# A change to a kernel

A Trainium2 kernel in raw Bass. Each change is traced through the code before it is run; then its result is given, and at the end why.

## The inputs

From the reference program:

~~~python
kernel_name = 'mk_perceiver_d2_seqx_r4_6d7c9e'
~~~

The reference program's inputs, by name, type and shape:

~~~text
x: float32 [1, 128, 256]
ctx_1024: float32 [1, 12544, 256]
mask_BxSxS2_ff1: float32 [1, 128, 12544]
L0_xattn_Wq: float32 [256, 256]
L0_xattn_bq: float32 [256]
L0_xattn_Wk: float32 [256, 256]
L0_xattn_bk: float32 [256]
L0_xattn_Wv: float32 [256, 256]
L0_xattn_bv: float32 [256]
L0_attn_ln1_w: float32 [256]
L0_attn_ln1_b: float32 [256]
L0_attn_q_w: float32 [64, 256]
L0_attn_q_b: float32 [64]
L0_attn_k_w: float32 [64, 256]
L0_attn_k_b: float32 [64]
L0_attn_v_w: float32 [256, 256]
L0_attn_v_b: float32 [256]
L0_attn_o_w: float32 [256, 256]
L0_attn_o_b: float32 [256]
L0_attn_ln2_w: float32 [256]
L0_attn_ln2_b: float32 [256]
L0_attn_f1_w: float32 [1024, 256]
L0_attn_f1_b: float32 [1024]
L0_attn_f2_w: float32 [256, 1024]
L0_attn_f2_b: float32 [256]
L0_ffn_w_gate: float32 [1024, 256]
L0_ffn_w_up: float32 [1024, 256]
L0_ffn_w_down: float32 [256, 1024]
L1_xattn_Wq: float32 [256, 256]
L1_xattn_bq: float32 [256]
L1_xattn_Wk: float32 [256, 256]
L1_xattn_bk: float32 [256]
L1_xattn_Wv: float32 [256, 256]
L1_xattn_bv: float32 [256]
L1_xattn_Wo: float32 [256, 256]
L1_xattn_bo: float32 [256]
L1_attn_time_decay: float32 [256]
L1_attn_time_first: float32 [256]
L1_attn_time_mix: float32 [256]
L1_attn_combined_mix: float32 [256]
L1_attn_Wk: float32 [256, 256]
L1_attn_Wv: float32 [256, 256]
L1_attn_Wr: float32 [256, 256]
L1_attn_Wo: float32 [256, 256]
L1_ffn_w1: float32 [1024, 256]
L1_ffn_conv_w: float32 [1024, 1, 3]
L1_ffn_conv_b: float32 [1024]
L1_ffn_w2: float32 [256, 1024]
~~~

## The kernel

This version passes the check below. Parts that the changes do not touch are left out, as marked.

~~~python
from contextlib import ExitStack
import concourse.bass as bass
from concourse import mybir
ALU = mybir.AluOpType
ACT = mybir.ActivationFunctionType
F32 = mybir.dt.float32
BF16 = mybir.dt.bfloat16
AX_X = mybir.AxisListType.X
P = 128
D = 256
DC = D // P
H = 16
HD = D // H
SK = 12544
TILES = 7
KB = TILES * P
NB = SK // KB
HALF = KB // 2
VW = 32
FF = 1024
FC = FF // P
# ... lines 22 to 26 left out
BLOCKS = 2 * NB
BIAS_CUT = 4 * P
PAIRS = 4
def perceiver(nc, a, out):
    with ExitStack() as ctx:
        def sb(name, shape, dt=F32):
            return ctx.enter_context(nc.sbuf_tensor(name, shape, dt))
        signals = {}
        def sig(name):
            if name not in signals:
                signals[name] = ctx.enter_context(nc.semaphore(name))
            return signals[name]
        ps_scores = ctx.enter_context(nc.psum_tensor("ps_scores", [P, 4, 512], F32))
        ps_max = ctx.enter_context(nc.psum_tensor("ps_max", [P, 2, 512], F32))
        ps_proj = ctx.enter_context(nc.psum_tensor("ps_proj", [P, 512], F32))
        ps_out = ctx.enter_context(nc.psum_tensor("ps_out", [P, 512], F32))
# ... lines 43 to 45 left out
        mask_t = [masks[:, KB * (2 + b):KB * (3 + b)] for b in range(2)]
        k_full = [sb(f"k_full{b}", [P, DC, KB]) for b in range(3)]
        k_high = [sb(f"k_high{b}", [P, DC, KB], BF16) for b in range(2)]
# ... lines 49 to 51 left out
        q_high = sb("q_high", [P, DC, 2, P], BF16)
        unread = sb("unread", [P, 2, HALF], BF16)
        tile_max = sb("tile_max", [P, H, 2])
        block_max = sb("block_max", [P, H])
        max_wide = [sb(f"max_wide{b}", [P, 4, 4, 32], BF16) for b in range(2)]
        max_rows = [sb(f"max_rows{b}", [P, 4 * P], BF16) for b in range(2)]
# ... lines 58 to 62 left out
        ident = sb("ident", [P, P])
        ident16 = sb("ident16", [P, P], BF16)
        causal = sb("causal", [P, P])
        ones = sb("ones", [P, P])
        minus16 = sb("minus16", [P, P], BF16)
        wq = [sb(f"wq{l}", [P, DC, D]) for l in range(2)]
# ... lines 69 to 77 left out
        stat = sb("stat", [P, 64])
# ... lines 79 to 91 left out
        def three(x, n=DC):
            return x.rearrange("p (c t) -> p c t", c=n)
# ... lines 94 to 102 left out
        hp, hc, hs = [three(x, FC) for x in cut(masks, [FC * (P + 2), FC * P, FC * P])]
# ... lines 104 to 117 left out
        def prob(T, half):
            return probs[:, (2 * T + half) % 4, :]
        HEADS = [[8 * c + 2 * g + z for c in range(2) for g in (2 * half, 2 * half + 1) for z in range(2)] for half in range(2)]
        def place(h):
            return 4 * (h % 8 // 2 % 2) + 2 * (h // 8) + h % 2
        def run_max(m):
# ... lines 124 to 129 stand in the diff
        EXTRA_AT = (0, 2, 3, 4)
        LAST_AT = 5
        def count_at(m, t):
            n = m % NB
            now, ahead = (0, 0, 0), (0, 0, 0)
            if n + 1 < NB:
                if t < LAST_AT:
                    now = (2 if n == 0 else int(t in EXTRA_AT), 2, 2)
                elif t == LAST_AT:
# ... lines 139 to 143 left out
        for l in range(2):
            done = {NB * l: 2 * H}
            for m in range(NB * l, NB * (l + 1)):
                for t in range(TILES):
# ... lines 148 to 156 left out
            assert all(done[m] == 2 * H for m in range(NB * l, NB * (l + 1)))
# ... lines 158 to 160 left out
        def tiles_of(u):
            return (slice(0, 2), slice(2, 4), slice(4, 5), slice(5, 7))[u]
        SUMS_AT, CHAIN_AT, ROWS_AT = 1, 5, 6
        LATE_AT = 2
        def first_bank(u):
            return (ps_scores[:, 2, :], ps_scores[:, 3, :], ps_out)[u % 3]
        def max_bank(m, j):
            return (ps_max[:, j % 2, :], ps_scores[:, j % 2, :])[j // 2 % 2 if m == 0 else 0]
        def max_reuse(m):
            return 4 if m == 0 else 2
        FIRST = [("k", 0, j, ("k_copied", j + 1)) for j in range(4)]
# ... lines 172 to 182 stand in the diff
        @block.sync
        def _(sp):
            def need(name, value):
                if value > 0:
                    sp.wait_ge(sig(name), value)
            def row(dst, name, n, said):
                sp.dma_start(dst, a[name].rearrange("(o n) -> o n", o=1).to_broadcast([P, n])).then_inc(sig(said), 16)
            def col(dst, name):
                sp.dma_start(dst, a[name]).then_inc(sig("consts"), 16)
            def load_ctx(m):
                need("v_ready", PAIRS * (m - 2))
                need("k_ready", 4 * (m - 2))
                sp.dma_start(ctx_t[m % 3][:, :, :], a["ctx_t"][:, m % NB]).then_inc(sig(f"ctx_loaded{m % 3}"), 16)
            def load_mask_n(m):
                need("max_free", 2 * H * (m - 1))
                sp.dma_start(mask_n[m % 2], a["mask_n"][:, m]).then_inc(sig(f"mask_n_loaded{m % 2}"), 16)
            def load_mask_t(m):
                need("scores_biased", TILES * (m - 1))
                need("bias_added", 2 * TILES * (m - 1))
                sp.dma_start(three(mask_t[m % 2], TILES), a["mask_t"][:, m]).then_inc(sig(f"mask_t_loaded{m % 2}"), 16)
            def load_q_weights(l):
                sp.dma_start(wq[l][:, :, :], a[f"L{l}_xattn_Wq"]).then_inc(sig(f"q_weights{l}"), 16)
# ... lines 205 to 266 left out
        def _(pool):
            def need(name, value):
                if value > 0:
                    pool.wait_ge(sig(name), value)
            nc.gpsimd.memset(ident[:, :], 0.0).then_inc(sig("pool_fill"), 1)
# ... lines 272 to 287 left out
            def bias(m, part):
# ... lines 289 to 291 left out
                nc.gpsimd.tensor_scalar(t, t, 1.0, 10000.0, ALU.subtract, ALU.mult).then_inc(sig("bias_t"), 1)
# ... lines 293 to 307 left out
            def high(m, c):
                pool.wait_ge(sig("k_copied"), 4 * m + 2 * c + 2)
                need("max_ready", 2 * H * (m - 1))
                nc.gpsimd.tensor_copy(k_high[m % 2][:, c, :], k_full[m % 3][:, c, :]).then_inc(sig("k_high"), 1)
            def add_bias(m, t):
                T = TILES * m + t
                for k in range(2):
                    pool.wait_ge(sig("scores_copied"), 2 * T + k + 1)
                    if k == 0 and t in (0, BIAS_CUT // P):
                        pool.wait_ge(sig("bias_t"), 2 * m + 1 + (t > 0))
                    p = prob(T, 1)[:, 512 * k:512 * (k + 1)].rearrange("p (h q) -> p h q", h=4)
                    nc.gpsimd.tensor_tensor(p, p, three(mask_t[m % 2], TILES)[:, t, :].unsqueeze(1).to_broadcast([P, 4, P]),
                                            ALU.add).then_inc(sig("bias_added"), 1)
            def max_change(m):
                pool.wait_ge(sig("max_chain"), 2 * m + 2)
                need("decay_ready", m - 1)
                nc.gpsimd.tensor_tensor(by_head(max_step[m % 2]), run_max(m - 1), run_max(m), ALU.subtract).then_inc(sig("max_changes"), 1)
            def decay_sums(m):
                pool.wait_ge(sig("decay_ready"), m + 1)
                need("acc_added", m)
                nc.gpsimd.tensor_tensor(acc[:, :, :], acc[:, :, :], decay[m % 2][:, :].unsqueeze(2).to_broadcast([P, H, HD + 1]),
                                        ALU.mult).then_inc(sig("acc_decayed"), 1)
            for c in range(DC):
# ... lines 331 to 344 stand in the diff
                    if l == 0 and 0 < m < NB - 1 and t in TERN_AT:
                        ternary(3 * (m - 1) + TERN_AT.index(t))
                    if t == 0 and 2 <= m + 1 < BLOCKS and m + 1 not in (NB, NB + 1):
                        high(m + 1, 1)
                    if t == 3 and m + 2 < BLOCKS and m + 2 not in (NB, NB + 1):
                        high(m + 2, 0)
# ... lines 351 to 356 left out
                if m == NB - 1:
                    for k in (NB, NB + 1):
                        for c in range(DC):
                            high(k, c)
        @block.scalar
        def _(act):
            def need(name, value):
                if value > 0:
                    act.wait_ge(sig(name), value)
# ... lines 366 to 371 stand in the diff
            def abs_sum(n):
                act.wait_ge(sig(f"tern_loaded{n}"), 16)
                act.wait_ge(sig("abs_sums"), n)
                junk = k_full[2][:, :, :].rearrange("p c k -> p (c k)").bitcast(BF16)[:, 0:2 * FF]
                nc.scalar.activation(junk, w_stage(n), ACT.Abs, accum_out=w_sum[:, n:n + 1]).then_inc(sig("abs_sums"), 1)
            def keys_out(m, j, bank=ps_proj):
                act.wait_ge(sig("k_ready"), 4 * m + j + 1)
                if j == 0:
                    need("scores_ready", 2 * TILES * (m - 2))
                    need("k_high", 2 * (m - 2))
                oc, half = j // 2, j % 2
                cols = slice(HALF * half, HALF * (half + 1))
                nc.scalar.activation(k_full[m % 3][:, oc, cols], bank[:, 0:HALF], ACT.Identity,
                                     bias=bk[m // NB][:, oc:oc + 1]).then_inc(sig("k_copied"), 1)
            def values_out(m, u, bank=ps_proj):
                act.wait_ge(sig("v_ready"), PAIRS * m + u + 1)
                at = tiles_of(u)
                need("pv_done", TILES * (m - 2) + at.stop)
                nc.scalar.copy(values[m % 2][:, at, :, 0:HD],
                               bank[:, 0:D * (at.stop - at.start)].rearrange("p (t h d) -> p t h d", h=H, d=HD)).then_inc(sig("v_copied"), 1)
            def max_out(m):
                act.wait_ge(sig("max_changes"), m + 1)
                need("acc_decayed", m - 1)
                nc.scalar.activation(decay[m % 2][:, :], max_step[m % 2][:, :], ACT.Exp).then_inc(sig("decay_ready"), 1)
            def rows_out(m, bank=ps_proj):
                act.wait_ge(sig("max_turned"), m + 1)
                need("scores_ready", 2 * TILES * (m - 1))
                nc.scalar.copy(max_rows[m % 2][:, :], bank[:, :].bitcast(BF16)[:, 0:4 * P]).then_inc(sig("max_copied"), 1)
            def sums_out(m):
# ... lines 401 to 420 stand in the diff
                if t in LENT_VALUES_AT and values_in_block(m + 1):
                    values_out(m + 1, LENT_VALUES_AT[t], ps_scores[:, 0, :])
                if t == ROWS_AT and m % NB + 1 < NB:
                    rows_out(m + 1, ps_scores[:, 0, :])
            def projected(m, t):
                if t in KEYS_AT and keys_in_block(m + 2):
                    keys_out(m + 2, KEYS_AT[t])
                if t in VALUES_AT and values_in_block(m + 1):
                    values_out(m + 1, VALUES_AT[t])
            def between_out(*units):
                for u in units:
                    what, m, j = BETWEEN[u]
                    (keys_out if what == "k" else values_out)(m, j, between_bank(u))
            for l in range(2):
                ln_root(5 * l)
                if l == 1:
                    between_out(14)
                turned(4 * l, ps_max[:, 0, 0:D], xn_t[:, :, :].rearrange("p c t -> p (c t)"))
                if l == 0:
                    keys_out(0, 0, first_bank(0))
                act.wait_ge(sig("q_turned"), l + 1)
                nc.scalar.activation(q_high[:, :, :, :].rearrange("p c z q -> p (c z q)"), ps_max[:, 1, :], ACT.Identity,
# ... lines 443 to 449 stand in the diff
                        (keys_out if what == "k" else values_out)(m, j, first_bank(u))
                    for u in range(1, 4):
                        first_out(u)
# ... lines 453 to 457 left out
                max_out(NB * l)
                rows_out(NB * l)
                for n in range(NB):
# ... lines 461 to 484 stand in the diff
                    act.wait_ge(sig("feat_min"), 1)
                    nc.scalar.activation(feat_e, feat_e, ACT.Exp).then_inc(sig("feat_exp"), 1)
                    between_out(4)
                    act.wait_ge(sig("feat_turned"), 1)
                    nc.scalar.copy(feat_t[0:FEAT, :], ps_max[0:FEAT, 0, 0:D]).then_inc(sig("feat_t_ready"), 1)
                    turned(2, ps_max[:, 0, 0:D], xn_t[:, :, :].rearrange("p c t -> p (c t)"))
                    between_out(5)
                    ln_root(3)
                    between_out(6)
                    turned(3, ps_max[:, 0, 0:D], xn_t[:, :, :].rearrange("p c t -> p (c t)"))
                    between_out(7)
                    for c in range(FC):
# ... lines 497 to 505 stand in the diff
                    nc.scalar.activation(gelu, ps_scores[:, 0:2, :].rearrange("p a n -> p (a n)"), ACT.Silu,
                                         scale=stat[:, 20:21]).then_inc(sig("silu_ready"), 1)
                    between_out(10, 11, 12, 13)
                    act.wait_ge(sig("hq_turned"), 1)
                    nc.scalar.copy(bigt.bitcast(BF16), ps_max[:, 0, :].bitcast(BF16)).then_inc(sig("hq_ready"), 1)
            turned(5, ps_max[:, 0, 0:D], xn_t[:, :, :].rearrange("p c t -> p (c t)"))
            ln_root(6)
            act.wait_ge(sig("turned"), 7)
            nc.scalar.copy(three(rt)[:, :, 1:P + 1], ps_max[:, 1, 0:D].rearrange("p (c t) -> p c t", c=DC)).then_inc(sig("turned_copied"), 1)
            act.wait_ge(sig("k_min"), 1)
            nc.scalar.activation(kk, kk, ACT.Exp).then_inc(sig("k_exp"), 1)
            act.wait_ge(sig("krv_ready"), 2)
            nc.scalar.activation(num, ps_scores[:, 2, 0:D], ACT.Exp, scale=-1.0).then_inc(sig("r_exp"), 1)
            act.wait_ge(sig("exponents"), 1)
            nc.scalar.activation(ee, dd, ACT.Exp).then_inc(sig("exps"), 1)
            ln_root(7)
            act.wait_ge(sig("gq_turned"), 1)
            nc.scalar.copy(xn_t[:, :, :].rearrange("p c t -> p (c t)").bitcast(BF16)[:, 0:D], ps_max[:, 0, :].bitcast(BF16)[:, 0:D]).then_inc(sig("gq_ready"), 1)
# ... lines 524 to 527 left out
            for g in range(2):
                act.wait_ge(sig("conv_done"), FC // 2 * (g + 1))
                half = slice(FC // 2 * g, FC // 2 * (g + 1))
                nc.scalar.activation(hs[:, half, :], hc[:, half, :], ACT.Silu).then_inc(sig("hs_ready"), 1)
            act.wait_ge(sig("sq_turned"), 1)
            nc.scalar.copy(hqt, ps_max[:, 1, :].bitcast(BF16)).then_inc(sig("sq_ready"), 1)
        @block.vector
        def _(dve):
            links = [0]
            def link(ins):
                links[0] += 1
                ins.then_inc(sig("dve_link"), 1)
                dve.wait_ge(sig("dve_link"), links[0])
# ... lines 541 to 543 left out
            def out_(ins, name, value=1):
                ins.then_inc(sig(name), 1)
                dve.wait_ge(sig(name), value)
            def need(name, value):
                if value > 0:
                    dve.wait_ge(sig(name), value)
            v = nc.vector
            def ln(k, src, dst, then):
                link(v.bn_stats(stat[:, 0:6], src))
                v.bn_aggr(stat[:, 6:8], stat[:, 0:6]).then_inc(sig("ln_var"), 1)
# ... lines 554 to 560 left out
            def quant(src, width, dst, wn, at):
# ... lines 562 to 564 left out
                link(v.tensor_scalar(stat[:, 15:16], stat[:, 14:15], 127.0, None, ALU.mult))
                for n, w in enumerate(wn):
                    note(v.tensor_scalar(stat[:, at + n:at + n + 1], stat[:, 13:14], 1.0 / 127.0, w_inv[:, w:w + 1], ALU.mult, ALU.mult))
                link(v.tensor_scalar(tmp_big(width), src, stat[:, 15:16], ROUND, ALU.mult, ALU.add))
# ... lines 569 to 572 left out
            def maximum(m, j):
                c, half, zz, g = max_of(j)
                h, J = 8 * c + 2 * g + zz, 2 * H * m + j
                if j == 0:
                    need("max_chain", 2 * m)
                dve.wait_ge(sig("max_ready"), J + 1)
                if m < NB:
                    if j % 8 == 0 and j < 16:
                        dve.wait_ge(sig(f"mask_n_loaded{m % 2}"), m // 2 * 16 + 16)
                    need("max_free", J - 1)
                    ins = v.tensor_tensor_reduce(unread[:, j % 2, :], max_bank(m, j)[:, 0:HALF], mask_n[m % 2][:, HALF * half:HALF * (half + 1)],
                                                 1.0, -3e38, ALU.add, ALU.max, tile_max[:, h, half:half + 1])
# ... lines 585 to 590 stand in the diff
                ins = v.tensor_reduce(block_max[:, :], tile_max[:, :, :], AX_X, ALU.max)
                if m < NB:
                    link(ins)
                    ins = v.tensor_scalar(block_max[:, :], block_max[:, :], 1 / MASK_SCALE, -1 / MASK_SCALE, ALU.mult, ALU.add)
# ... lines 595 to 598 left out
                need("max_turned", m - 1)
                need("max_changes", m)
                v.tensor_tensor(run_max(m), by_head(block_max), run_max(m - 1), ALU.max).then_inc(c, 1)
                dve.wait_ge(c, 2 * m + 2)
            def weight_scales(sums, cols, ready):
# ... lines 604 to 606 left out
                out_(v.tensor_copy(w_inv[:, cols], w_mean[:, cols]), "w_scaled", 1 + cols.start // 3)
            def late_sums():
                for n in (3, 4):
                    dve.wait_ge(sig(f"tern_loaded{n}"), 16)
                    v.tensor_reduce(w_sum[:, n:n + 1], w_stage(n), AX_X, ALU.add, apply_absolute_value=True).then_inc(sig("late_sums"), 1)
# ... lines 612 to 616 left out
            def add_sums(m):
                dve.wait_ge(sig("acc_decayed"), m + 1)
                dve.wait_ge(sig("sums_turned"), m + 1)
                v.tensor_tensor(acc[:, :, :], acc[:, :, :], ps_proj[:, :].rearrange("p (h w) -> p h w", h=H)[:, :, 0:HD + 1],
                                ALU.add).then_inc(sig("acc_added"), 1)
            def bias_first(m, t):
                T = TILES * m + t
                if t in (0, BIAS_CUT // P):
                    dve.wait_ge(sig("bias_t"), 2 * m + 1 + (t > 0))
                dve.wait_ge(sig("scores_ready"), 2 * T + 1)
                need("pv_done", T - 1)
                v.tensor_tensor(prob(T, 0).rearrange("p (h q) -> p h q", h=8),
# ... lines 629 to 635 stand in the diff
            hd = lambda t: t.rearrange("p (h d) -> p h d", h=H)
            for l in range(2):
                x_in = xs[l]
                ln(5 * l, x_in[:, :], xn[:, :], ("xn_ready", l + 1))
# ... lines 640 to 642 left out
                link(v.tensor_tensor(qf, ps_proj[:, 0:D], bq[l][:, :], ALU.add))
                qz5 = qz.rearrange("p (y e z d) -> p y e z d", y=2, z=2, d=HD)
                for zz in range(2):
                    v.tensor_scalar(qz5[:, zz, :, zz, :], qf.rearrange("p (e z d) -> p e z d", z=2, d=HD)[:, :, zz, :],
# ... lines 647 to 654 stand in the diff
                    weight_scales(ps_out[:, 0:3], slice(0, 3), "w_sums")
                for n in range(NB):
                    m = NB * l + n
                    for t in range(TILES):
# ... lines 659 to 665 stand in the diff
                        if m == BLOCKS - 1 and t == SUMS_AT:
                            late_sums()
                        if m == BLOCKS - 1 and t == LATE_AT:
                            weight_scales(ps_proj[:, 0:2], slice(3, 5), "late_w_sums")
                            late_ternary(3)
                            late_ternary(4)
                        for k, j in behind_weighing:
                            maximum(k, j)
                        if t == CHAIN_AT and n + 1 < NB:
                            chain(m + 1)
                        for k, j in ahead:
                            maximum(k, j)
# ... lines 678 to 680 left out
                link(v.tensor_tensor(hd(probs[:, 1, 0:D]), acc[:, :, 0:HD], rden[:, :].unsqueeze(2).to_broadcast([P, H, HD]), ALU.mult))
# ... lines 682 to 742 left out
            for c in range(DC):
# ... lines 744 to 746 left out
                ins = v.scalar_tensor_tensor(out=xm3[:, c, :], in0=(before, after)[c], scalar=c_mix[:, c:c + 1], in1=xm3[:, c, :],
# ... lines 748 to 796 left out
            for c in range(FC):
                ins = v.scalar_tensor_tensor(out=hc[:, c, :], in0=hp[:, c, 2:P + 2], scalar=conv_w[:, c, 2:3], in1=hc[:, c, :],
# ... lines 799 to 806 left out
        def _(pe):
            mm, tr = nc.tensor.matmul, nc.tensor.transpose
            def need(name, value):
                if value > 0:
                    pe.wait_ge(sig(name), value)
# ... lines 812 to 819 left out
            def values_in(m, u, bank=ps_proj):
# ... lines 821 to 824 left out
                for t in range(at.start, at.stop):
                    for c in range(DC):
                        last = mm(bank[:, D * (t - at.start):D * (t - at.start + 1)], ctx_t[m % 3][:, c, P * t:P * (t + 1)], wv[l][:, c, :],
                                  start=(c == 0), stop=(c == DC - 1))
                last.then_inc(sig("v_ready"), 1)
            def keys_in(m, j, bank=ps_proj):
                l, oc, half = m // NB, j // 2, j % 2
# ... lines 832 to 834 left out
                for c in range(DC):
                    last = mm(bank[:, 0:HALF], wk[l][:, c, P * oc:P * (oc + 1)], ctx_t[m % 3][:, c, HALF * half:HALF * (half + 1)],
                              start=(c == 0), stop=(c == DC - 1))
                last.then_inc(sig("k_ready"), 1)
            def maximum(m, j):
                c, half, zz, g = max_of(j)
                rows, J = slice(32 * g, 32 * (g + 1)), 2 * H * m + j
                if j % H == 0:
                    pe.wait_ge(sig("k_high"), 2 * m + c + 1)
# ... lines 844 to 869 stand in the diff
            def weigh(m, t):
                T = TILES * m + t
                if t == 0:
                    pe.wait_ge(sig("v_copied"), PAIRS * m + PAIRS)
                    need("sums_copied", m)
                    if m == 0:
                        pe.wait_ge(sig("w_scaled"), 1)
                for half in range(2):
                    pe.wait_ge(sig(f"exp_done{half}"), T + 1)
                    for j, h in enumerate(HEADS[half]):
                        g, c, o = h % 4, h // 4, place(h)
                        last = mm(ps_out[VW * g:VW * (g + 1), P * c:P * (c + 1)], values[m % 2][:, t, h, :],
                                  prob(T, half)[:, P * o:P * (o + 1)], start=(t == 0 and half == 0 and j < 4), stop=(t == TILES - 1),
                                  skip_group_check=True)
                last.then_inc(sig("pv_done"), 1)
            def turn_sums(m):
                pe.wait_ge(sig("sums_copied"), m + 1)
                for c in range(4):
                    last = tr(ps_proj[:, P * c:P * (c + 1)], out_t[:, P * c:P * (c + 1)], ident[:, :])
                last.then_inc(sig("sums_turned"), 1)
            def turn_max(m, bank=ps_proj):
                pe.wait_ge(sig("max_chain"), 2 * m + 2)
                for r in range(4):
                    last = tr(bank[:, :].bitcast(BF16)[:, P * r:P * (r + 1)], max_wide[m % 2][:, r, :, :].rearrange("p g w -> p (g w)"), ident16[:, :])
                last.then_inc(sig("max_turned"), 1)
            read_by = [None]
            def proj_free(then):
                if read_by[0]:
# ... lines 898 to 904 stand in the diff
                    values_in(m + 1, LENT_VALUES_AT[t], lent(m, t))
                if t == ROWS_AT and m % NB + 1 < NB:
                    turn_max(m + 1, lent(m, t))
                if t in KEYS_AT and keys_in_block(m + 2):
                    proj_free(("k_copied", 4 * (m + 2) + KEYS_AT[t] + 1))
                    keys_in(m + 2, KEYS_AT[t])
                if t in VALUES_AT and values_in_block(m + 1):
                    proj_free(("v_copied", PAIRS * (m + 1) + VALUES_AT[t] + 1))
                    values_in(m + 1, VALUES_AT[t])
# ... lines 914 to 925 stand in the diff
                turn(xn, ps_max[:, 0, :]).then_inc(sig("turned"), 1)
                pe.wait_ge(sig(f"q_weights{l}"), 32)
                pe.wait_ge(sig("turned_copied"), 4 * l + 1)
                project(ps_proj[:, 0:D], wq[l]).then_inc(sig("q_ready"), 1)
                if l == 0:
                    keys_in(0, 0, first_bank(0))
                pe.wait_ge(sig("qz_ready"), 2 * (l + 1))
                if l == 1:
                    between_read(14)
                for zz in range(2):
# ... lines 936 to 943 stand in the diff
                        if u > 2:
                            pe.wait_ge(sig(FIRST[u - 3][3][0]), FIRST[u - 3][3][1])
# ... lines 946 to 958 stand in the diff
                    pe.wait_ge(sig("k_copied"), 8)
                    pe.wait_ge(sig("abs_sums"), 3)
                    mm(ps_out[:, 0:3], ones[:, :], w_sum[:, 0:3], start=True, stop=True).then_inc(sig("w_sums"), 1)
                for n in range(NB):
                    m = NB * l + n
                    for t in range(TILES):
                        scores(m, t)
                        behind_scores, behind_weighing, ahead = MAXIMA[m, t]
                        for k, j in behind_scores:
                            maximum(k, j)
# ... lines 969 to 973 left out
                        elif n > 0:
                            weigh(m - 1, TILES - 1)
                        for k, j in behind_weighing:
                            maximum(k, j)
                        if m == BLOCKS - 1 and t == LATE_AT:
                            proj_free(("w_scaled", 2))
                            pe.wait_ge(sig("late_sums"), 2)
                            mm(ps_proj[:, 0:2], ones[:, :], w_sum[:, 3:5], start=True, stop=True).then_inc(sig("late_w_sums"), 1)
# ... lines 982 to 990 left out
                if l == 0:
                    pe.wait_ge(sig("mid_weights"), 16 * 9)
                    pe.wait_ge(sig("ln1_applied"), 1)
                    turn(xn, ps_max[:, 0, :]).then_inc(sig("turned"), 1)
                    pe.wait_ge(sig("turned_copied"), 2)
                    project(ps_proj[:, 0:QKV], w_qkv).then_inc(sig("qkv_ready"), 1)
# ... lines 997 to 1002 left out
                    mm(ps_proj[:, 0:P], feat_t[0:FEAT, P:2 * P], feat_t[0:FEAT, 0:P], start=True, stop=True).then_inc(sig("att_ready"), 1)
                    pe.wait_ge(sig("att_masked"), 1)
                    pe.wait_ge(sig("v_one"), 1)
                    mm(ps_proj[:, 0:D + 1], att, vone[:, 0:D + 1], start=True, stop=True).then_inc(sig("num_ready"), 1)
                    between_in(5)
                    pe.wait_ge(sig("lin_ready"), 1)
                    turn(tmp, ps_max[:, 0, :]).then_inc(sig("turned"), 1)
                    pe.wait_ge(sig("turned_copied"), 3)
                    project(ps_proj[:, 0:D], w_o).then_inc(sig("o_ready"), 1)
                    between_in(6, 7)
                    pe.wait_ge(sig("ln2_applied"), 1)
                    turn(xn, ps_max[:, 0, :]).then_inc(sig("turned"), 1)
# ... lines 1015 to 1027 left out
                    for c in range(DC):
                        last = tr(ps_max[:, 0, :].bitcast(BF16)[:, P * c:P * (c + 1)], xq[:, P * c:P * (c + 1)], ident16[:, :])
# ... lines 1030 to 1033 left out
                    for n in range(2):
                        for half in range(2):
                            for k in range(DC):
                                last = mm(ps_scores[:, 2 * n + half, :], xqt[:, P * k:P * (k + 1)],
                                          tern[n][:, FF * k + 512 * half:FF * k + 512 * (half + 1)], start=(k == 0), stop=(k == DC - 1))
                    last.then_inc(sig("gate_ready"), 1)
                    between_in(10, 11, 12, 13)
                    pe.wait_ge(sig("hq_made"), 1)
                    for c in range(FC):
                        last = tr(ps_max[:, 0, :].bitcast(BF16)[:, P * c:P * (c + 1)], xq[:, P * c:P * (c + 1)], ident16[:, :])
                    last.then_inc(sig("hq_turned"), 1)
                    pe.wait_ge(sig("hq_ready"), 1)
                    for c in range(FC):
                        last = mm(ps_proj[:, 0:D], bigt.bitcast(BF16)[:, P * c:P * (c + 1)], tern[2][:, D * c:D * (c + 1)],
# ... lines 1048 to 1059 stand in the diff
                for o in range(DC):
                    for c in range(DC):
# ... lines 1062 to 1069 stand in the diff
            last.then_inc(sig("gq_turned"), 1)
            tr(ps_proj[:, 0:P], stat[:, 24:25].to_broadcast([P, P]), ident[:, :]).then_inc(sig("step_rows"), 1)
            pe.wait_ge(sig("gq_ready"), 1)
            pe.wait_ge(sig("late_ternary"), 1)
            gqt = xn_t[:, :, :].rearrange("p c t -> p (c t)").bitcast(BF16)
            for c in range(FC):
                for k in range(DC):
# ... lines 1077 to 1086 stand in the diff
            last.then_inc(sig("sq_turned"), 1)
            pe.wait_ge(sig("sq_ready"), 1)
            pe.wait_ge(sig("late_ternary"), 2)
            for c in range(FC):
                last = mm(ps_proj[:, 0:D], hqt[:, P * c:P * (c + 1)], tern[4][:, D * c:D * (c + 1)], start=(c == 0), stop=(c == FC - 1))
            last.then_inc(sig("w2_ready"), 1)
def laid_out(inputs):
    import numpy as np
    def cols(w):
        n_out, n_in = w.shape
        return w.T.reshape(n_in // P, P, n_out).transpose(1, 0, 2)
    def by_part(v):
        return v.reshape(-1, P).T
    i = {k: np.asarray(v) for k, v in inputs.items()}
    got = {
        "x": i["x"][0],
        "ctx_t": i["ctx_1024"][0].T.reshape(DC, P, NB, KB).transpose(1, 2, 0, 3),
        "mask_n": i["mask_BxSxS2_ff1"][0].reshape(P, NB, KB),
        "mask_t": i["mask_BxSxS2_ff1"][0].reshape(P, NB, TILES, P).transpose(3, 1, 2, 0),
# ... lines 1106 to 1142 left out
~~~

## The check

Each version is built for the chip and then run in the instruction-level simulator with its race detector on. The run must end, and the outputs must be finite and agree with the reference within bounds. A version can fail by a data race, a semaphore race, a deadlock, NaN or inf, wrong values, a read of memory that it has not written, or a refusal by the build. The simulator fills memory that was never written with NaN and refuses most reads of bytes that still belong to an earlier tile. The race detector takes semaphore waits and drains, with what follows from them, as order. Queue order serves between TensorE's matmuls and transposes, except in the row-tile case below; on another engine it does not order a compute instruction's write after an earlier compute instruction's read, whatever the distance. It also counts as data races, when nothing orders them, two engines on one PSUM bank and 32-partition quadrant, reads included; two matmuls from different row tiles of one tiling mode into one bank and quadrant; and two Pool instructions in which different Q7 cores both read or both write the same 16 partitions, the cores being counted from each operand's start partition. A wait on an engine's compute instruction covers its earlier compute instructions. Most reads of SBUF or PSUM bytes last written under another tensor's name are refused, padding included.

## Change 1, to the kernel above

~~~diff
--- before.py
+++ after.py
@@ -124,6 +124,14 @@
             return max_wide[m % 2][:, :, :, 0:1].rearrange("p (c z) g o -> p c g (z o)", c=DC)
         def by_head(x):
             return x[:, :].rearrange("p (c g z) -> p c g z", c=DC, z=2)
+        def is_last(m):
+            return m % NB == NB - 1
+        def scores_in(T, half):
+            if is_last(T // TILES) and T % TILES % 2 and half == 0:
+                return ps_max[:, :, :]
+            return ps_scores[:, 2 * half:2 * half + 2, :]
+        def pair_bank(i):
+            return (ps_max[:, :, :], ps_scores[:, 0:2, :], ps_scores[:, 2:4, :])[i % 3]
         def max_of(j):
             c, half, zz, g = j // 16, j // 8 % 2, j // 4 % 2, j % 4
             return c, half, zz, g
@@ -172,11 +180,15 @@
         FIRST += [("v", 0, u, ("v_copied", u + 1)) for u in range(PAIRS)]
         FIRST += [("k", 1, j, ("k_copied", 4 + j + 1)) for j in range(4)]
         BETWEEN = [("k", NB, j) for j in range(4)] + [("k", NB + 1, j) for j in range(4)]
-        BETWEEN += [("v", NB + 1, u) for u in range(PAIRS)] + [("k", NB + 2, j) for j in range(4)]
+        BETWEEN += [("v", NB, u) for u in range(PAIRS)] + [("k", NB + 2, j) for j in range(3)]
+        BESIDE = [("k", NB + 2, 3)] + [("v", NB + 1, u) for u in range(PAIRS)]
+        BESIDE_AT = (1, 4, 7, 10, 13)
         def keys_in_block(m):
             return m < BLOCKS and m not in (NB, NB + 1, NB + 2)
         def values_in_block(m):
-            return m < BLOCKS and m != NB + 1
+            return m < BLOCKS and m not in (NB, NB + 1)
+        def beside_bank(u):
+            return (ps_out, ps_proj)[u % 2]
         def between_bank(u):
             return (ps_max[:, 1, :], ps_out)[u % 2]
         block = ctx.enter_context(nc.Block())
@@ -331,14 +343,15 @@
                 high(0, c)
             for part in range(2):
                 bias(0, part)
-            for c in range(DC):
-                high(1, c)
+            high(1, 0)
             for m in range(BLOCKS):
                 l, n = divmod(m, NB)
                 if n == 0:
                     max_change(m)
+                if m == 0:
+                    high(1, 1)
                 for t in range(TILES):
-                    if l == 0:
+                    if l == 0 and not is_last(m):
                         add_bias(m, t)
                     if t == 0 and n > 0:
                         decay_sums(m - 1)
@@ -366,6 +379,9 @@
             def ln_root(k):
                 act.wait_ge(sig("ln_var"), k + 1)
                 nc.scalar.activation(stat[:, 9:10], stat[:, 7:8], ACT.Sqrt, bias=ln_eps).then_inc(sig("ln_std"), 1)
+            def root_table():
+                act.wait_ge(sig("ones_set"), 1)
+                nc.scalar.activation(stat[:, 30:31], ones[:, 0:1], ACT.Sqrt).then_inc(sig("table_loaded"), 1)
             def turned(k, src, dst):
                 act.wait_ge(sig("turned"), k + 1)
                 nc.scalar.copy(dst, src).then_inc(sig("turned_copied"), 1)
@@ -401,20 +417,23 @@
                 act.wait_ge(sig("pv_done"), TILES * m + TILES)
                 need("sums_turned", m)
                 nc.scalar.copy(out_t[:, :], ps_out[:, :]).then_inc(sig("sums_copied"), 1)
-            def scores_half(half):
-                return ps_scores[:, 2 * half:2 * half + 2, :].rearrange("p a n -> p (a n)")
+            def scores_half(T, half):
+                return scores_in(T, half).rearrange("p a n -> p (a n)")
             def copy_second(T):
                 act.wait_ge(sig("scores_ready"), 2 * T + 2)
                 need("pv_done", T - 1)
                 for k in range(2):
                     nc.scalar.copy(prob(T, 1)[:, 512 * k:512 * (k + 1)], ps_scores[:, 2 + k, :]).then_inc(sig("scores_copied"), 1)
             def exp_in_place(T, half):
-                act.wait_ge(sig(("scores_biased", "bias_added")[half]), (T + 1, 2 * T + 2)[half])
+                if is_last(T // TILES):
+                    act.wait_ge(sig("last_biased"), 2 * (T % TILES) + 2 - half)
+                else:
+                    act.wait_ge(sig(("scores_biased", "bias_added")[half]), (T + 1, 2 * T + 2)[half])
                 nc.scalar.activation(prob(T, half), prob(T, half), ACT.Exp).then_inc(sig(f"exp_done{half}"), 1)
             def exp_scores(T, half):
                 act.wait_ge(sig("scores_ready"), 2 * T + half + 1)
                 need("pv_done", T - 1)
-                nc.scalar.activation(prob(T, half), scores_half(half), ACT.Exp).then_inc(sig(f"exp_done{half}"), 1)
+                nc.scalar.activation(prob(T, half), scores_half(T, half), ACT.Exp).then_inc(sig(f"exp_done{half}"), 1)
             def lent_out(m, t):
                 if t == 0 and m % NB > 0:
                     sums_out(m - 1)
@@ -443,7 +462,8 @@
                                      scale=1.0 if l else MASK_SCALE).then_inc(sig("q_copied"), 1)
                 nc.scalar.copy(q_pad[:, :, :].rearrange("p c n -> p (c n)"), ps_max[:, 1, :]).then_inc(sig("q_copied"), 1)
                 if l == 1:
-                    between_out(15)
+                    for what, m, j in BESIDE:
+                        (keys_out if what == "k" else values_out)(m, j, beside_bank(BESIDE.index((what, m, j))))
                 if l == 0:
                     def first_out(u):
                         what, m, j, said = FIRST[u]
@@ -461,24 +481,29 @@
                     m = NB * l + n
                     for t in range(TILES):
                         T = TILES * m + t
-                        if l == 0:
+                        if l == 0 and is_last(m):
+                            exp_in_place(T, 1)
+                            exp_in_place(T, 0)
+                            lent_out(m, t)
+                            projected(m, t)
+                        elif l == 0:
                             copy_second(T)
                             exp_in_place(T, 0)
                             lent_out(m, t)
                             projected(m, t)
                             exp_in_place(T, 1)
                         else:
-                            exp_scores(T, 0)
-                            exp_scores(T, 1)
+                            exp_scores(T, int(is_last(m)))
+                            exp_scores(T, 1 - int(is_last(m)))
                             lent_out(m, t)
                             projected(m, t)
                         if t == ROWS_AT and n + 1 < NB:
                             max_out(m + 1)
                 sums_out(NB * l + NB - 1)
                 if l == 0:
-                    between_out(0)
+                    root_table()
                     ln_root(1)
-                    between_out(1)
+                    between_out(0, 1)
                     ln_root(2)
                     between_out(2, 3)
                     turned(1, ps_max[:, 0, 0:D], xn_t[:, :, :].rearrange("p c t -> p (c t)"))
@@ -497,9 +522,10 @@
                         act.wait_ge(sig("f1_ready"), 4 * (c // 4) + 4)
                         nc.scalar.activation(three(gelu, FC)[:, c, :], ps_scores[:, c // 4, 128 * (c % 4):128 * (c % 4) + 128],
                                              ACT.Gelu, bias=b_f1[:, c:c + 1]).then_inc(sig("gelu_ready"), 1)
-                    between_out(8)
+                    act.wait_ge(sig("table_loaded"), 1)
+                    root_table()
                     ln_root(4)
-                    between_out(9)
+                    between_out(8, 9)
                     act.wait_ge(sig("xq_turned"), 1)
                     nc.scalar.copy(bigt.bitcast(BF16)[:, 0:D], ps_max[:, 0, :].bitcast(BF16)[:, 0:D]).then_inc(sig("xq_ready"), 1)
                     act.wait_ge(sig("gate_ready"), 1)
@@ -585,6 +611,12 @@
                 else:
                     ins = v.tensor_reduce(tile_max[:, h, half:half + 1], ps_max[:, j % 2, 0:HALF], AX_X, ALU.max)
                 ins.then_inc(sig("max_free"), 1)
+            def pair_maximum(m, i):
+                if i == 0:
+                    need("max_chain", 2 * m)
+                dve.wait_ge(sig("max_ready"), 2 * H * m + 2 * i + 2)
+                two = pair_bank(i)
+                v.tensor_reduce(tile_max[:, i, :], two[:, :, 0:HALF], AX_X, ALU.max).then_inc(sig("max_free"), 2)
             def chain(m):
                 c = sig("max_chain")
                 dve.wait_ge(sig("max_free"), 2 * H * (m + 1))
@@ -629,7 +661,17 @@
                                 ps_scores[:, 0:2, :].rearrange("p a (h q) -> p (a h) q", q=P),
                                 three(mask_t[m % 2], TILES)[:, t, :].unsqueeze(1).to_broadcast([P, 8, P]),
                                 ALU.add).then_inc(sig("scores_biased"), 1)
-            link(v.memset(ones[:, :], 1.0))
+            def bias_last(m, t):
+                T = TILES * m + t
+                dve.wait_ge(sig("bias_t"), 2 * m + 2)
+                need("pv_done", T - 1)
+                for half in (1, 0):
+                    dve.wait_ge(sig("scores_ready"), 2 * T + 1 + half)
+                    v.tensor_tensor(prob(T, half).rearrange("p (h q) -> p h q", h=8),
+                                    scores_in(T, half).rearrange("p a (h q) -> p (a h) q", q=P),
+                                    three(mask_t[m % 2], TILES)[:, t, :].unsqueeze(1).to_broadcast([P, 8, P]),
+                                    ALU.add).then_inc(sig("last_biased"), 1)
+            out_(v.memset(ones[:, :], 1.0), "ones_set")
             link(v.memset(minus16[:, :], -1.0))
             link(v.memset(ln_eps, LN_EPS))
             dve.wait_ge(sig("x_loaded"), 16)
@@ -647,8 +689,12 @@
                                     HD ** -0.5, None, ALU.mult).then_inc(sig("qz_ready"), 1)
                 dve.wait_ge(sig("wide_filled"), 2)
                 link(v.memset(run_max(NB * l - 1), -1e30))
-                for j in range(2 * H):
-                    maximum(NB * l, j)
+                if l == 0:
+                    for j in range(2 * H):
+                        maximum(0, j)
+                else:
+                    for i in range(H):
+                        pair_maximum(NB, i)
                 link(v.memset(acc[:, :, :], 0.0))
                 chain(NB * l)
                 if l == 0:
@@ -659,7 +705,9 @@
                         behind_scores, behind_weighing, ahead = MAXIMA[m, t]
                         for k, j in behind_scores:
                             maximum(k, j)
-                        if l == 0:
+                        if l == 0 and is_last(m):
+                            bias_last(m, t)
+                        elif l == 0:
                             bias_first(m, t)
                         if t == SUMS_AT and n > 0:
                             add_sums(m - 1)
@@ -844,26 +892,43 @@
                 need("max_free", J + 1 - max_reuse(m))
                 mm(max_bank(m, j)[:, 0:HALF], q_high[rows, c, zz, :],
                    k_high[m % 2][rows, c, HALF * half:HALF * (half + 1)], start=True, stop=True).then_inc(sig("max_ready"), 1)
+            def pair_maximum(m, h):
+                c, rows = h // 8, slice(32 * (h % 8 // 2), 32 * (h % 8 // 2) + 32)
+                if h % 8 == 0:
+                    pe.wait_ge(sig("k_high"), 2 * m + c + 1)
+                need("max_free", 2 * H * m + 2 * (h - 2))
+                for half in range(2):
+                    mm(pair_bank(h)[:, half, 0:HALF], q_high[rows, c, h % 2, :],
+                       k_high[m % 2][rows, c, HALF * half:HALF * (half + 1)], start=True, stop=True).then_inc(sig("max_ready"), 1)
             def scores(m, t):
                 T = TILES * m + t
                 if t == 0:
+                    if m % NB == 0:
+                        pe.wait_ge(sig("q_copied"), 2 * (m // NB) + 2)
                     pe.wait_ge(sig("max_copied"), m + 1)
                     pe.wait_ge(sig("k_copied"), 4 * m + 4)
                 if t - 1 in LENT_VALUES_AT and values_in_block(m + 1):
                     pe.wait_ge(sig("v_copied"), PAIRS * (m + 1) + LENT_VALUES_AT[t - 1] + 1)
-                if T <= TILES * NB:
+                spare = is_last(m) and t > 0
+                if m < NB and spare:
+                    pe.wait_ge(sig("max_free"), 2 * H * NB)
+                    pe.wait_ge(sig("last_biased"), 2 * t - 1)
+                    if t == 1:
+                        pe.wait_ge(sig("scores_biased"), T - 1)
+                elif m < NB:
                     need("scores_biased", T)
                     need("scores_copied", 2 * T)
-                else:
-                    pe.wait_ge(sig("exp_done0"), T)
+                elif m > NB or t > 0:
+                    pe.wait_ge(sig("exp_done0"), T - int(spare))
                     pe.wait_ge(sig("exp_done1"), T)
+                banks = [scores_in(T, g // 2)[:, g % 2, :] for g in range(4)]
                 for g in range(4):
                     rows = slice(32 * g, 32 * (g + 1))
-                    mm(ps_scores[:, g, :], minus16[rows, :], max_rows[m % 2][rows, :], start=True, stop=True)
+                    mm(banks[g], minus16[rows, :], max_rows[m % 2][rows, :], start=True, stop=True)
                 for c in range(DC):
                     for g in range(4):
                         rows = slice(32 * g, 32 * (g + 1))
-                        last = mm(ps_scores[:, g, D * c:D * (c + 1)], k_full[m % 3][rows, c, P * t:P * (t + 1)],
+                        last = mm(banks[g][:, D * c:D * (c + 1)], k_full[m % 3][rows, c, P * t:P * (t + 1)],
                                   q_pad[rows, c, :], start=False, stop=True, skip_group_check=True)
                         if c == DC - 1 and g % 2 == 1:
                             last.then_inc(sig("scores_ready"), 1)
@@ -898,7 +963,10 @@
                     pe.wait_ge(sig(read_by[0][0]), read_by[0][1])
                 read_by[0] = then
             def lent(m, t):
-                pe.wait_ge(sig("scores_biased" if m < NB else "exp_done0"), TILES * m + t + 1)
+                if m == NB - 1:
+                    pe.wait_ge(sig("last_biased"), 2 * t)
+                else:
+                    pe.wait_ge(sig("scores_biased" if m < NB else "exp_done0"), TILES * m + t + 1)
                 return ps_scores[:, 0, :]
             def projections(m, t):
                 if t in LENT_VALUES_AT and values_in_block(m + 1):
@@ -914,12 +982,23 @@
             def between_read(u):
                 what, m, j = BETWEEN[u]
                 pe.wait_ge(sig("k_copied" if what == "k" else "v_copied"), 4 * m + j + 1 if what == "k" else PAIRS * m + j + 1)
+            def beside_read(u):
+                what, m, j = BESIDE[u]
+                pe.wait_ge(sig("k_copied" if what == "k" else "v_copied"), 4 * m + j + 1 if what == "k" else PAIRS * m + j + 1)
+            def beside_in(u):
+                what, m, j = BESIDE[u]
+                if u > 1:
+                    beside_read(u - 2)
+                (keys_in if what == "k" else values_in)(m, j, beside_bank(u))
             def between_in(*units):
                 for u in units:
                     what, m, j = BETWEEN[u]
                     if u > 1:
                         between_read(u - 2)
                     (keys_in if what == "k" else values_in)(m, j, between_bank(u))
+            def idle_products(n):
+                for _ in range(n):
+                    mm(ps_out[:, 0:D], ident[:, :], wq[0][:, 0, :], start=True, stop=True)
             pe.wait_ge(sig("idents"), 3)
             for l in range(2):
                 pe.wait_ge(sig("xn_ready"), l + 1)
@@ -936,8 +1015,6 @@
                     for c in range(DC):
                         last = tr(ps_max[:, 1, P * (2 * c + zz):P * (2 * c + zz + 1)], qz[:, D * zz + P * c:D * zz + P * (c + 1)], ident[:, :])
                 last.then_inc(sig("q_turned"), 1)
-                if l == 1:
-                    between_in(15)
                 if l == 0:
                     def first_in(u):
                         what, m, j, said = FIRST[u]
@@ -946,13 +1023,19 @@
                         (keys_in if what == "k" else values_in)(m, j, first_bank(u))
                     for u in range(1, 4):
                         first_in(u)
-                pe.wait_ge(sig("q_copied"), 2 * (l + 1))
-                for j in range(2 * H):
-                    maximum(NB * l, j)
-                    if l == 0 and j % 4 == 3:
-                        first_in(4 + j // 4)
-                if l == 1:
-                    between_read(15)
+                pe.wait_ge(sig("q_copied"), 2 * l + 1)
+                if l == 0:
+                    for j in range(2 * H):
+                        maximum(0, j)
+                        if j % 4 == 3:
+                            first_in(4 + j // 4)
+                else:
+                    for i in range(H):
+                        pair_maximum(NB, i)
+                        if i in BESIDE_AT:
+                            beside_in(BESIDE_AT.index(i))
+                    for u in range(len(BESIDE)):
+                        beside_read(u)
                 read_by[0] = ("max_copied", NB * l + 1)
                 turn_max(NB * l)
                 if l == 0:
@@ -1048,12 +1131,15 @@
                                   start=(c == 0), stop=(c == FC - 1))
                     last.then_inc(sig("down_ready"), 1)
                     between_in(14)
+            idle_products(3)
             pe.wait_ge(sig("ov_ready"), 1)
             turn(xn, ps_max[:, 0, :]).then_inc(sig("turned"), 1)
             pe.wait_ge(sig("turned_copied"), 6)
             project(ps_proj[:, 0:D], wo).then_inc(sig("wo_ready"), 1)
+            idle_products(4)
             pe.wait_ge(sig("rn_ready"), 1)
             turn(xn, ps_max[:, 1, :]).then_inc(sig("turned"), 1)
+            idle_products(4)
             pe.wait_ge(sig("xm_ready"), DC)
             pe.wait_ge(sig("mid_weights"), 16 * 13)
             for n in (0, 2, 1):
@@ -1062,8 +1148,10 @@
                         last = mm(ps_scores[:, n, P * o:P * (o + 1)], w_kvro[:, n, c, P * o:P * (o + 1)],
                                   three(xm)[:, c, :], start=(c == 0), stop=(c == DC - 1))
                 last.then_inc(sig("krv_ready"), 1)
+            idle_products(18)
             pe.wait_ge(sig("wkv_ready"), 1)
             project(ps_proj[:, 0:D], w_kvro[:, 3], three(num)).then_inc(sig("rwkv_ready"), 1)
+            idle_products(7)
             pe.wait_ge(sig("gq_made"), 1)
             for c in range(DC):
                 last = tr(ps_max[:, 0, :].bitcast(BF16)[:, P * c:P * (c + 1)], hq[:, P * c:P * (c + 1)], ident16[:, :])
@@ -1077,10 +1165,12 @@
                     last = mm(ps_scores[:, c // 4, P * (c % 4):P * (c % 4 + 1)], tern[3][:, FF * k + P * c:FF * k + P * (c + 1)],
                               gqt[:, P * k:P * (k + 1)], start=(k == 0), stop=(k == DC - 1))
             last.then_inc(sig("w1_ready"), 1)
+            idle_products(11)
             for c in range(FC):
                 pe.wait_ge(sig("hs_ready"), c // (FC // 2) + 1)
                 last = tr(ps_scores[:, 2 + c // 4, P * (c % 4):P * (c % 4 + 1)], hs[:, c, :], ident[:, :])
             last.then_inc(sig("hs_turned"), 1)
+            idle_products(8)
             pe.wait_ge(sig("sq_made"), 1)
             for c in range(FC):
                 last = tr(ps_max[:, 1, :].bitcast(BF16)[:, P * c:P * (c + 1)], hq[:, P * c:P * (c + 1)], ident16[:, :])
~~~

### Trace

1. The diff, hunk by hunk.
- Helpers: `is_last`, `scores_in` (ps_max or ps_scores), `pair_bank` (ps_max, ps_scores 0:2, ps_scores 2:4).
- Lists: BETWEEN shrinks to 15 entries and BESIDE gains 5, with banks ps_out and ps_proj; `values_in_block` drops NB.
- Pool: `high(1, 1)` moves after `max_change(0)`; `add_bias` is skipped for block NB-1.
- Scalar: `root_table` writes stat column 30; new exp order in last blocks; BESIDE outputs follow the q_pad copy; `between_out` calls move.
- Vector: `pair_maximum`, `bias_last` (`last_biased`), `ones_set`.
- Tensor: `pair_maximum`, new waits in `scores` and `lent`, `beside_in`/`beside_read`, `idle_products` into ps_out. The q_copied wait before the maxima falls from `2 * (l + 1)` to `2 * l + 1`, and the full wait moves into `scores`.

2. Constants: NB = 12544/896 = 14, BLOCKS = 28, TILES = 7, H = 16. Key order on k_ready: BETWEEN u = 12, 13, 14 gives block 16 j = 0, 1, 2, then BESIDE gives j = 3. Value order: block 14 from u = 8 to 11, then block 15 from BESIDE. Block 14 is dropped from `values_in_block`, so no unit is made twice or missed. The thresholds `4 * m + j + 1` and `PAIRS * m + j + 1` still match.

3. BESIDE banks. Is ps_out free for u = 0? BETWEEN[13] used ps_out; `between_read(14)` waits k_copied 4*16+3 = 67, and that Scalar instruction comes after unit 13's copy. ps_proj held the q projection, read by Vector before qz_ready, which Tensor waits for at 4. At u = 2, `beside_read(0)` waits k_copied 68, and Scalar reaches that copy without needing any maximum. No cycle closes here.

4. Block 13 scores. At t = 1, T = 92: waits are max_free 448, last_biased 1 and scores_biased 91. `bias_first` ran for 13*7 = 91 tiles, so 91 is reachable. Half 0 goes to ps_max, whose maxima are all freed. At t = 2, last_biased 3 covers both reads of t = 0 and the half 1 read of t = 1, so ps_scores 0:2 and 2:4 are free. At t = 6, last_biased 11 covers half 1 of t = 5. Scalar waits 2t+1 for half 1 and 2t+2 for half 0, matching the (1, 0) order in `bias_last`. `lent` is not called for m = 13, because block 14 values are excluded and ROWS needs a next block. This holds.

5. Layer 1 scores. At m = 14, t = 0 no exp wait is made, but `max_copied` 15 follows the chain, which follows all pair reductions of ps_scores. In block 27 with t > 0, exp_done0 T-1 and exp_done1 T fit the swapped order and the alternating bank.

6. Pair banks: three pairs rotate, and `need("max_free", 2 * H * m + 2 * (h - 2))` with h = 3 asks 448+... The base is 2*16*14 = 448, so h = 3 asks 450, one pair reduced, which is pair 0, the previous user of ps_max. For h = 15 it asks 474, thirteen pairs, through pair 12. Rotation is sound. At h = 0 it asks 444, already passed in layer 0.

7. The weakened wait. Scalar does two reads of the same bank after q_turned: the q_high activation reads `ps_max[:, 1, :]` and increments q_copied, then `nc.scalar.copy(q_pad[...], ps_max[:, 1, :])` increments it again. Tensor now waits `pe.wait_ge(sig("q_copied"), 2 * l + 1)`, which only the first read meets. Can a maximum write bank 1 while the second read is pending?

8. Layer 0. `maximum(0, 1)` writes `max_bank(0, 1)` = ps_max[:, 1]. Before it, j = 0 waits k_high 1. Pool's `high(0, 0)` waits k_copied 2. Scalar produces k_copied 1 from `keys_out(0, 0)` before the q copies, and the second from `first_out(1)`, issued after the q_pad copy. A wait on an engine's compute instruction covers its earlier compute instructions, so q_pad's read is finished. Layer 0 closes through k_high.

9. Layer 1. q_copied must be 3, which the layer 1 q_high activation gives; 4 comes from q_pad. `pair_maximum(14, 0)` then waits k_high 29 and max_free 444. Pool's `high(14, 0)` waits k_copied 58, produced by BETWEEN units 0 and 1, and max_ready 416. Those come between the layers, well before the q_pad copy. So k_high 29 gives no order here, and neither does max_free.

10. Its first product writes ps_max bank 0; the second, half = 1, writes `pair_bank(0)[:, 1, 0:HALF]`, ps_max bank 1, columns 0 to 447, on all partitions. No wait sits between the two products. Scalar's q_pad copy reads all 512 columns of that bank. The first `beside_in` comes at i = 1, too late, and q_copied 4 is waited for only in `scores`. Nothing orders the read before the write. The Trainium skill's PSUM page makes a Tensor write and a Scalar read on one bank and quadrant a collision even at different addresses, and here the addresses overlap as well. Back-to-back issue also leaves a real window: after the q_high increment Tensor needs only one earlier product, while Scalar has a 512-column copy to do.

11. Remaining places. `ones_set` orders the memset before `root_table`; the later root_table also waits table_loaded 1 before rewriting stat column 30. `high(1, 1)` after `max_change(0)` needs max_chain 2, which depends on the block 0 maxima and on nothing that waits for `high(1, 1)`, so no cycle. `idle_products` reads wq[0], waited for by q_weights0, and writes ps_out. Its first call follows the last `sums_out`; whether tail lines read ps_out or the bytes of wq[0] are reused is in lines left out, and no finding rests on that.

12. Weighing. Counts and bank rotation hold, with no deadlock found. The unordered q_pad read against the first layer 1 pair's bank 1 write is certain from the printed waits. The forecast is a data race on ps_max bank 1 at the start of layer 1, between Scalar's copy into q_pad and Tensor's `pair_maximum(14, 0)`; wrong q_pad values would be only a consequence.

Verdict before the run: it fails with a data race (chance of passing: 4 in 100).

### Result

The version failed with a data race.

~~~text
PsumBankConflict: PSUM bank conflict (core 0): PE WRITE(ps_max) and the earlier Activation READ(ps_max) both use PSUM bank 5, partitions 0-31, and nothing orders them: the earlier instruction is Activation instruction #580 and engine PE is only synchronized with Activation instructions through #579.
Prior Instruction I-2380 : ACT TensorCopy out=[dt.float32@q_pad_set:[[512, 128], [1, 512]]] in=[dt.float32@ps_max_set+512:[[1024, 128], [1, 512]]]  update:S[q_copied]++1
Current Instruction I-11609 :  PE Matmult out=[dt.float32@ps_max_set+512:[[1024, 128], [1, 448]]] in=[dt.bfloat16@k_high0_set+448:[[1792, 32], [1, 448]], dt.bfloat16@q_high_set:[[512, 32], [1, 128]]] start_tensor_calc=True stop_tensor_calc=True tile_size=(32, 128) tile_position=(0, 0)  update:S[max_ready]++1
~~~

## Trying a fix

Steps 7, 9 and 10 found this fault. Activation #580 is the layer 1 `q_pad` read of `ps_max` bank 5; #579 is the `q_high` activation, which already satisfies `q_copied` 3. The PE write is `pair_maximum(14, 0)`, half 1. Tensor needs `q_copied` 4 there.

~~~diff
--- before.py
+++ after.py
@@ -1024,5 +1024,5 @@
                     for u in range(1, 4):
                         first_in(u)
-                pe.wait_ge(sig("q_copied"), 2 * l + 1)
+                pe.wait_ge(sig("q_copied"), 2 * (l + 1))
                 if l == 0:
                     for j in range(2 * H):
~~~

The wait for `q_copied` 4 puts the `q_pad` copy before both products of the first pair. In layer 0 the count 2 adds no cycle: `k_high` 1 already needs `k_copied` 2, which Scalar gives after that copy. The copy needs no maximum, so no deadlock arises. Pair rotation and BESIDE counts stay as traced. What remains is a second fault hidden later, most likely in the tail, where `idle_products` meets left-out lines. Chance of passing: 83 in 100.

The patched version passed the check.

The run confirms that waiting for `q_copied` 4 before the first layer 1 pair cures the race; the patched version was not run on a chip. It gives up the early start of that pair's half 0 product, which writes the other `ps_max` bank. A wait placed before the half 1 product would also do. In layer 0 `k_high` 1 already gave the order. The feared tail fault did not appear.

## Why change 1 failed

A wait for a count of a counter that only one engine's compute instructions raise covers the compute instruction that brings the counter there, and that engine's earlier compute instructions, but not the next one. Before the change, `2 * (l + 1)` covered both Scalar reads ahead of any layer 1 maximum.

The Trainium skill's PSUM page gives the bank rule: a Tensor write against a Scalar read of one bank and quadrant raises `PSUM_COLLISION`. Such a read mostly returns wrong data, so a chip would be exposed (not run).

The trace in hindsight. The forecast was right. Steps 9 and 10 decided it: the waits that are left before the first layer 1 pair were met by earlier work, so they give no order after the second Scalar read. Step 8's closing of layer 0 through `k_copied` 2 recounts correctly. Step 11 left the tail use of `ps_out` and `wq[0]` open because of left-out lines; the patched version keeps those `idle_products` calls and passes, which settles the doubt for the check only.

To carry over. When a wait on a counter is lowered so that work starts earlier, list every read and write that the dropped counts covered. Then check that each instruction issued before the later full wait that conflicts with one of them, on the same bytes or on the same PSUM bank and quadrant, is ordered after it by another wait.
